# A change to a kernel

A Trainium2 kernel in raw Bass. Each change is traced through the code before it is run; then its result is given, and at the end why.

## The inputs

From the reference program:

~~~python
kernel_name = 'mk_gnn_preln_d2_gnn_r8_0fe3b5'
~~~

The reference program's inputs, by name, type and shape:

~~~text
x: float32 [6250, 64]
src: int32 [200000]
dst: int32 [200000]
edge_attr_64: float32 [200000, 64]
edge_weight: float32 [200000]
L0_gnn_W: float32 [64, 64]
L0_gnn_b: float32 [64]
L1_gnn_W_msg: float32 [128, 64]
L1_gnn_b_msg: float32 [64]
L1_gnn_W_upd: float32 [64, 64]
L1_gnn_b_upd: float32 [64]
L1_gnn_eps: float32 [1]
~~~

## The kernel

This version passes the check below. Parts that the changes do not touch are left out, as marked.

~~~python
import concourse.bass as bass
from concourse import mybir
from contextlib import ExitStack
def two_layer_gnn(
    nc: bass.Bass,
    x: bass.AP,
    src: bass.AP,
    dst: bass.AP,
    edge_attr: bass.AP,
    edge_weight: bass.AP,
    W0: bass.AP,
    b0: bass.AP,
    W_msg: bass.AP,
    b_msg: bass.AP,
    W_upd: bass.AP,
    b_upd: bass.AP,
    eps: bass.AP,
    out: bass.AP,
):
    fp32 = mybir.dt.float32
    i32 = mybir.dt.int32
    u16 = mybir.dt.uint16
# ... lines 23 to 26 left out
    ALU = mybir.AluOpType
    ACT = mybir.ActivationFunctionType
    AX = mybir.AxisListType
    N, D = x.shape
    E = src.shape[0]
    P = 128
    NB = -(-N // P)
    FULL = N // P
    TAIL = N - FULL * P
    KB = 7
    UNITS = NB // KB
    assert UNITS * KB == NB and FULL == NB - 1 and TAIL > 0
    KD = KB * D
    J = 8
    G = P * J
    SLOTS = 4
    NG = -(-E // G)
    NG = -(-NG // SLOTS) * SLOTS
    BODIES = NG // SLOTS
    LAST = NG - 1
    assert (NG - 1) * G < E <= NG * G
    TWICE = NG * G - E
    assert TWICE % J == 0
    WIN = 72
    MAXW = -(-N // WIN)
    DA = D + 1
    HALF = (P, NG - P)
    ROWS2 = (HALF[1] - 1) // 16 * 16
    LN_EPS = 1e-5
    DEG_EPS = 1e-6
    JA = 4
    JH = J - JA
    WT = 10
    KH = 2
    KW = -(-NB // KH)
    WP = 1
    TILES = SLOTS * JA
    COLS = TILES * WT
    RING = 8
    BANKS1 = 4
    GCOLS = JA * WT
    assert KH * KW * WT <= 512 and TILES % RING == 0 and KH * P <= 256 and RING == 2 * JA
    KA = KB
    NA = UNITS
    SPAN = KA * P
    PICKS = 2
    J0 = J - PICKS
    GATHERED = BODIES * JH
    BANKS = (3, 5)
    SPLIT = 2
    ROUND_STEPS = 10 + TILES
    h0_table = nc.dram_tensor("h0_table", (N, D), fp32, kind="Internal").ap()
    p1_table = nc.dram_tensor("p1_table", (N, D), fp32, kind="Internal").ap()
    keys = nc.dram_tensor("keys", (KB, NG, PICKS * P), i16, kind="Internal").ap()
    least = nc.dram_tensor("least", (JA, NG), fp32, kind="Internal").ap()
    QB = (KB + 1) // 2
    BANK = 512
    assert QB * P == BANK and KB * DA <= BANK
    CONSTS = 7
    ctx = ExitStack()
    with ctx:
        def sb(name, shape, dt=fp32):
            return ctx.enter_context(nc.sbuf_tensor(name, shape, dt))
        def sem(name):
            return ctx.enter_context(nc.semaphore(name))
# ... lines 92 to 97 left out
        W1b_sb = sb("W1b_sb", [P, P])
# ... lines 99 to 103 left out
        with nc.sbuf_tensor("adj", [P, KH * KW, COLS], fp32) as adj, \
                nc.sbuf_tensor("hot_p", [P, RING, KH * P], fp32) as hot_p, \
                nc.sbuf_tensor("hot_c", [P, RING, WP, KW * WT], fp32) as hot_c:
# ... lines 107 to 110 left out
        eT = sb("eT", [P, J // 2 * P])
# ... lines 112 to 167 left out
        deg = sb("deg", [P, 2, KB])
        sums_sb = sb("sums_sb", [P, N + WIN])
        idx = sb("idx", [P, SLOTS, J], i32)
        rows = sb("rows", [P, SLOTS, J, DA])
        ea = sb("ea", [P, SLOTS, J * D])
        src_f = ea[:, :, :].rearrange("p s d -> p (s d)").rearrange("p (h e) -> p h e", h=2)
        room = sb("room", [P, 4 * J * D])
        w_raw = room[:, :].rearrange("p (h e) -> p h e", h=2)
        pre = room[:, 0:2 * J * D].rearrange("p (i e) -> p i e", i=2)
        msg = room[:, 2 * J * D:].rearrange("p (i e) -> p i e", i=2)
        hT = room[:, 0:2 * BANK].rearrange("p (i q e) -> p i q e", i=2, q=QB)
        dw = sb("dw", [P, SLOTS, 2, J + 1])
        onehot = sb("onehot", [P, SLOTS * (JH + 1) * WIN])
        hots1 = [onehot[:, i * (JH + 1) * WIN:(i + 1) * (JH + 1) * WIN].rearrange("p (j w) -> p j w", w=WIN)
                 for i in range(SLOTS)]
        spare = h_sb[:, :, :].rearrange("p n d -> p (n d)")
        hots = [onehot[:, i * J * WIN:(i + 1) * J * WIN].rearrange("p (j w) -> p j w", j=J) for i in range(2)]
        hots += [spare[:, i * J * WIN:(i + 1) * J * WIN].rearrange("p (j w) -> p j w", j=J) for i in range(2)]
        msgs = [msg[:, 0, :], msg[:, 1, :]]
        msgs += [spare[:, 2 * J * WIN + i * J * D:2 * J * WIN + (i + 1) * J * D] for i in range(2)]
        wall = room[:, 0:SLOTS * (JH + 1) * DA].rearrange("p (s j f) -> p s j f", s=SLOTS, j=JH + 1)
        wrows = [wall[:, s, :, :] for s in range(SLOTS)]
        tick = sb("tick", [1, SLOTS])
        ps = ctx.enter_context(nc.psum_tensor("ps", [P, 8, 512], fp32))
        psW = [ps[:, 0, 0:WIN], ps[:, 7, 0:WIN]]
        psT = ps[:, 1, :]
        psM = ps[:, 2, :]
        psR = [ps[:, 3:5, :], ps[:, 5:7, :]]
        psU = [ps[:, 1 + i, 0:KB * DA] for i in range(2)]
        psN = [ps[:, 1 + i, 0:KD] for i in range(2)]
        psH = [ps[:, 5 + i, :].rearrange("p (q e) -> p q e", q=QB) for i in range(2)]
        psP = [ps[:, 7 * i, 0:KD] for i in range(2)]
        psS = ps[:, 7, :]
        psG = ps[:, 3, 0:192]
        psC = ps[0:1, 1, 0:2 * P]
        psA = [ps[:, 1 + i, 0:KH * KW * WT] for i in range(BANKS1)]
        psX = ps[:, 5, 0:COLS]
        psL = ps[:, 5, 0:KH * KW * WT]
        psY = ps[:, 6, 0:SLOTS * DA].rearrange("p (s f) -> p s f", f=DA)
        s_w = sem("weights_loaded")
        s_x = [sem(f"x_loaded{u}") for u in range(UNITS)]
        s_src = sem("src_loaded")
        s_dst = sem("dst_loaded")
        s_wt = sem("edge_weight_loaded")
        s_pad = sem("last_block_padded")
# ... lines 213 to 275 left out
        s_win = [sem("window0_summed"), sem("window1_summed")]
        s_acc = [sem("window0_added"), sem("window1_added")]
# ... lines 278 to 280 left out
        s_more_acc = [sem("more_window0_added"), sem("more_window1_added")]
# ... lines 282 to 294 left out
        def unit(t, u):
            return t[:, u * KB:(u + 1) * KB, :]
        def nodes(u):
            return sums_sb[0:D, u * KB * P:(u + 1) * KB * P].rearrange("f (n p) -> f n p", p=P)
        def block_nodes(n):
            return sums_sb[:, n * P:(n + 1) * P]
        @block.sync
        def _(sp):
# ... lines 303 to 309 left out
            def blocks(table, lo, hi):
                return table[lo * P:hi * P, :].rearrange("(n p) d -> p n d", p=P)
            def load_edges(to, a, loaded):
                sp.dma_start(to[:, 0, :], a[0:P * G].rearrange("(r e) -> r e", e=G)).then_inc(loaded, 16)
                sp.dma_start(to[0:ROWS2, 1, :],
                             a[P * G:(P + ROWS2) * G].rearrange("(r e) -> r e", e=G)).then_inc(loaded, 16)
                sp.dma_start(to[ROWS2:HALF[1] - 1, 1, :],
                             a[(P + ROWS2) * G:LAST * G].rearrange("(r e) -> r e", e=G)).then_inc(loaded, 16)
                sp.dma_start(to[HALF[1] - 1:HALF[1], 1, :],
                             a[E - G:E].rearrange("(r e) -> r e", e=G)).then_inc(loaded, 16)
            def load_x(u):
                if u < UNITS - 1:
                    sp.dma_start(unit(x_sb, u), blocks(x, u * KB, (u + 1) * KB)).then_inc(s_x[u], 16)
                else:
                    sp.dma_start(x_sb[:, u * KB:FULL, :], blocks(x, u * KB, FULL)).then_inc(s_x[u], 16)
                    sp.dma_start(x_sb[0:TAIL, FULL, :], x[FULL * P:N, :]).then_inc(s_x[u], 16)
# ... lines 326 to 332 left out
            def store(table, u, done):
                if u < UNITS - 1:
                    sp.dma_start(blocks(table, u * KB, (u + 1) * KB), unit(h_sb, u)).then_inc(done, 16)
                else:
                    sp.dma_start(blocks(table, u * KB, FULL), h_sb[:, u * KB:FULL, :]).then_inc(done, 16)
                    sp.dma_start(table[FULL * P:N, :], h_sb[0:TAIL, FULL, :]).then_inc(done, 16)
            def load_bc(b, q):
                v = keys.rearrange("k g e -> k (g e)")[:, bass.ds((b * SLOTS + q) * (PICKS * P), PICKS * P)]
                sp.dma_start(src_bc[:, q % 2, :, 0:PICKS * P], v.rearrange("(a k) n -> a k n", a=1).to_broadcast(
                    [P, KB, PICKS * P])).then_inc(s_bc[q % 2], 16)
# ... lines 343 to 345 left out
            for half in range(2):
                r = HALF[half]
                sp.wait_ge(s_least, half + 1)
                sp.dma_start(least[:, half * P:half * P + r].rearrange("j g -> g j"),
                             tile_lo[0:r, half, :], allow_slow_non_contiguous=True).then_inc(s_leastw, 16)
            sp.wait_ge(s_leastw, 32)
            sp.dma_start(lo_bc[:, :, :], least.rearrange("(a j) g -> a j g", a=1).to_broadcast(
# ... lines 353 to 368 left out
            for h in range(2):
                sp.dma_start(W1a_sb[h * D:(h + 1) * D, h * D:(h + 1) * D], W_msg[0:D, :]).then_inc(s_w, 16)
                sp.dma_start(W1b_sb[h * D:(h + 1) * D, h * D:(h + 1) * D], W_msg[D:2 * D, :]).then_inc(s_w, 16)
            for h in range(2):
                sp.dma_start(Wu_sb[h * D:(h + 1) * D, :], W_upd).then_inc(s_w, 16)
            sp.dma_start(bu_bc[:, :], b_upd.rearrange("(a n) -> a n", a=1).to_broadcast([P, D])).then_inc(s_w, 16)
            sp.dma_start(eps_sb[:, :], eps.rearrange("(a n) -> a n", a=1).to_broadcast([P, 1])).then_inc(s_w, 16)
            def load_ea(g, s):
                at = E - G if isinstance(g, int) and g == LAST else g * G
                v = edge_attr[bass.ds(at, G), :].rearrange("(j p) d -> p j d", j=J)
                sp.dma_start(ea[:, s, :].rearrange("p (j d) -> p j d", j=J), v).then_inc(s_ea[s], 16)
# ... lines 380 to 382 left out
            def next_bc(b, q):
                sp.wait_ge(s_pick, b * SLOTS + (q - 1))
                load_bc(b, q)
# ... lines 386 to 404 left out
        def _(pool):
# ... lines 406 to 409 left out
            nc.gpsimd.iota(iota_i[:, :], pattern=[[1, KH * P]], base=0, channel_multiplier=0).then_inc(s_const, 1)
            nc.gpsimd.memset(rows[:, :, :, D:DA], 1.0).then_inc(s_const, 1)
            nc.gpsimd.iota(node_i[:, :], pattern=[[0, 1]], base=0,
                           channel_multiplier=1).then_inc(s_const, 1)
# ... lines 414 to 426 left out
                def gathers(turn, tiles):
                    for s in range(SLOTS):
                        pool.wait_ge(s_const, CONSTS)
                        pool.wait_ge(s_idx[s], turn)
                        pool.wait_ge(s_used[s], turn)
                        if s == 0:
                            pool.sem_inc(s_passed, 1)
                        for j in tiles:
                            nc.gpsimd.indirect_dma_start(
                                out=rows[:, s, j, 0:D], out_offset=None, in_=table[:, :],
                                in_offset=bass.IndirectOffsetOnAxis(ap=idx[:, s, j:j + 1].bitcast(u32), axis=0),
                            ).then_inc(s_gat[s], 16)
# ... lines 439 to 442 left out
        def _(act):
            def copy_dw(layer, g, slot):
                if layer == 0:
                    nc.scalar.copy(dw[:, slot, 1, 0:JH].unsqueeze(2), w_tab[:, JA:J, bass.ds(g, 1)])
                    nc.scalar.copy(dw[:, slot, 0, 0:JH + 1].unsqueeze(2),
                                   dst_tab[:, JA:J + 1, bass.ds(g, 1)]).then_inc(s_dw[layer], 1)
                else:
                    nc.scalar.copy(dw[:, slot, 0, 0:J].unsqueeze(2),
                                   dst_tab[:, 0:J, bass.ds(g, 1)]).then_inc(s_dw[layer], 1)
            def copy_scal(g, s):
                nc.scalar.copy(scal[:, s, :, :], adj_tab[:, bass.ds(g, 1), :, :].rearrange(
                    "p g q j -> p (g q) j")).then_inc(s_scal, 1)
            def copy_idx(g, s):
                nc.scalar.copy(idx[:, s, :].unsqueeze(2), src_tab[:, :, bass.ds(g, 1)]).then_inc(s_idx[s], 1)
            def square(layer, u):
                act.wait_ge(s_sub[layer], u + 1)
                if u >= 2:
                    act.wait_ge(s_var[layer], u - 1)
                nc.scalar.activation(sq[:, u % 2, :, :], unit(h_sb, u), ACT.Square).then_inc(s_sq[layer], 1)
            def root(layer, u):
                at = slice(u * KB, (u + 1) * KB)
                act.wait_ge(s_var[layer], u + 1)
                nc.scalar.activation(ln_m[:, 2, at], ln_m[:, 1, at], ACT.Sqrt, bias=ln_eps[:, 0:1],
                                     scale=1.0 / D).then_inc(s_std[layer], 1)
            def high(u):
                nc.scalar.copy(parts[:, 0, :, u, :], unit(h_sb, u)).then_inc(s_hi, 1)
            def take(first, to, done):
                for half in range(2):
                    r = HALF[half]
                    act.wait_ge(s_tr, first + half + 1)
                    for m in range(2):
                        last = nc.scalar.copy(
                            to[:, 4 * m:4 * m + 4, half * P:half * P + r],
                            psR[half][:, m, :].rearrange("p (j g) -> p j g", g=P)[:, :, 0:r])
                    last.then_inc(done, 1)
# ... lines 478 to 501 left out
            def copy_block(b, t):
                act.wait_ge(s_block, b * TILES + (t + 1 + RING))
                nc.scalar.copy(adj[:, :, t * WT:(t + 1) * WT],
                               psA[t % BANKS1].rearrange("p (k w) -> p k w", w=WT)).then_inc(s_adj, 1)
            def copy_blocks(b, s, more):
                for j in range(JA):
                    copy_block(b, s * JA + j)
                if more:
                    act.wait_ge(s_tile, b * TILES + s * JA)
                    copy_scal(b * SLOTS + (s + 3), (s + 3) % SLOTS)
            def copy_sums(b):
                act.wait_ge(s_sumT, b + 1)
                nc.scalar.copy(xs[:, :], psX).then_inc(s_sumTc, 1)
            def hot(layer, b, s):
                act.wait_ge(s_dw[layer], b * SLOTS + (s + 1))
                act.wait_ge(s_done, b * SLOTS + (layer * NG + s + 1))
                for j in range(J):
                    last = nc.scalar.activation(hots[s][:, j, :], iota[:, :], ACT.Abs, scale=-1.0,
                                                bias=dw[:, s, 0, j:j + 1])
                last.then_inc(s_dist[layer], 1)
                act.wait_ge(s_dist[layer], b * SLOTS + (s + 1))
                nc.scalar.activation(hots[s], hots[s], ACT.Relu, scale=-1.0,
                                     bias=1.0).then_inc(s_oh[layer], 1)
            for s in range(SLOTS):
                copy_blocks(0, s, True)
            def weigh(b, s, next_g):
                act.wait_ge(s_gat[s], b * (16 * JH) + 16 * JH)
                copy_idx(next_g, s)
                act.wait_ge(s_dw[0], b * SLOTS + (s + 1))
                act.wait_ge(s_done, b * SLOTS + (s + 1))
                for j in range(JH):
                    last = nc.scalar.activation(wrows[s][:, j, :], rows[:, s, JA + j, :], ACT.Copy,
                                                scale=dw[:, s, 1, j:j + 1])
                last.then_inc(s_used[s], 1)
            def next_dw(b, s):
                act.wait_ge(s_done, b * SLOTS + (s + 1))
                copy_dw(0, b * SLOTS + s, s % SLOTS)
# ... lines 539 to 562 left out
            def copy_hT(v):
                act.wait_ge(s_ht, v + 1)
                if v >= 2:
                    act.wait_ge(s_tab, v - 1)
                    act.wait_ge(s_seed, v - 1)
                nc.scalar.copy(hT[:, v % 2, 0:QB - 1, :], psH[v % 2][:, 0:QB - 1, :])
                nc.scalar.copy(hT[0:D, v % 2, QB - 1, :], psH[v % 2][0:D, QB - 1, :]).then_inc(s_htc, 1)
            def seed(v):
                act.wait_ge(s_htc, v + 1)
                nc.scalar.activation(nodes(v)[:, 0:KB:2, :], hT[0:D, v % 2, :, :], ACT.Copy,
                                     scale=scale1[0:D, 0:1])
                nc.scalar.activation(nodes(v)[:, 1:KB:2, :], hT[D:P, v % 2, 0:QB - 1, :], ACT.Copy,
                                     scale=scale1[D:P, 0:1]).then_inc(s_seed, 1)
            def high_of(u):
                act.wait_ge(s_tabc, u + 1)
                high(u)
# ... lines 579 to 599 left out
            def message(b, s):
                act.wait_ge(s_et, b * SLOTS + (s + 1))
                nc.scalar.copy(eT[:, :], psT[:, :]).then_inc(s_etc, 1)
                hot(1, b, s)
                act.wait_ge(s_used[s], b + (1 + BODIES + 1))
                nc.scalar.activation(msgs[s], pre[:, s % 2, :], ACT.Gelu_apprx_tanh).then_inc(s_msg, 1)
            act.wait_ge(s_tabw[1], (UNITS + 1) * 16)
            act.wait_ge(s_parts, UNITS)
# ... lines 608 to 622 left out
        def _(pe):
            pe.wait_ge(s_const, CONSTS)
            def turn(a, half, to):
                r = HALF[half]
                v = a[0:r, half, :].rearrange("r (j p) -> r j p", j=J)
                for j in range(J):
                    last = nc.tensor.transpose(to[:, j // 4, (j % 4) * P:(j % 4) * P + r],
                                               v[:, j, :], ident[0:r, 0:r])
                last.then_inc(s_tr, 1)
# ... lines 632 to 648 left out
            nc.tensor.matmul(psS[:, 0:NG], ones_row[:, :], row_f[:, 0, :],
                             start=True, stop=True).then_inc(s_base_ps, 1)
            pe.wait_ge(s_wt, 64)
            for half in range(2):
                pe.wait_ge(s_dwt, half + 1)
                turn(w_raw, half, psR[half])
            def picks(b, q):
# ... lines 656 to 669 left out
                last.then_inc(s_picked, 1)
            def block_product(to, one, two):
                for k in range(KH):
                    for i in range(WP):
                        last = nc.tensor.matmul(to[:, k * KW * WT:(k + 1) * KW * WT], one[:, k * P:(k + 1) * P],
                                                two[:, i, :], start=(i == 0), stop=(i == WP - 1))
                return last
            def blocks_of(b, s):
                for j in range(JA):
                    t = s * JA + j
                    pe.wait_ge(s_tile, b * TILES + (t + 1))
                    pe.wait_ge(s_adj, b * TILES + (t + 1))
                    block_product(psA[t % BANKS1], hot_p[:, t % RING, :], hot_c[:, t % RING, :, :]).then_inc(
                        s_block, 1)
            def adjacency_sums(b):
                pe.wait_ge(s_adj, b * TILES + (TILES + BANKS1))
                pe.wait_ge(s_sumTc, b + 1)
                for n in range(NB):
                    h = n % 2 * D
                    last = nc.tensor.matmul(psX[h:h + D, :], h_sb[:, n, :], adj[:, n, :],
                                            start=(n < 2), stop=(n >= NB - 2))
                last.then_inc(s_sumT, 1)
            def sums_back(b):
                pe.wait_ge(s_sumTc, b + 2)
                pe.wait_ge(s_wd, b + 1)
                pe.wait_ge(s_sumc, b + 1)
                for s in range(SLOTS):
                    nc.tensor.matmul(psY[0:GCOLS, s, 0:D], xs[:, s * GCOLS:(s + 1) * GCOLS], eye2[:, :],
                                     start=True, stop=True)
                    last = nc.tensor.matmul(psY[0:GCOLS, s, D:DA],
                                            wd[:, 1, s, :, :].rearrange("p j w -> p (j w)"), ones_col[:, :],
                                            start=True, stop=True)
                last.then_inc(s_sum, 1)
            def further_rounds(b, more):
                with pe.If((more & (1 << SLOTS)) > 0):
                    count = pe.value_load(row_b[0:1, bass.ds(b, 1), 0], min_val=1, max_val=N)
                    before = pe.value_load(row_b[0:1, bass.ds(b, 1), 1], min_val=0, max_val=N * BODIES)
                    pe.wait_ge(s_sumTc, b + 2)
                    pe.sem_inc(s_passed, 1)
                    with pe.Fori(0, count) as i:
                        k = (before + i) * (TILES + 1)
                        for t in range(TILES):
                            pe.wait_ge(s_st, k + (t + 1))
                            block_product(psL, slow_p, slow_c).then_inc(s_sp, 1)
                        pe.wait_ge(s_st, k + (TILES + 1))
                        nc.tensor.matmul(psX[D:DA, :], ones_col[:, :],
                                         slow_wd[:, 1, :, :, :].rearrange("p s j w -> p (s j w)"),
                                         start=True, stop=True)
                        for n in range(NB):
                            last = nc.tensor.matmul(psX[0:D, :], h_sb[:, n, :], adj[:, n, :],
                                                    start=(n == 0), stop=(n == NB - 1))
                        last.then_inc(s_sp, 1)
            def product(layer, s, lhs, width, sets, done):
                n = J if layer else JH + 1
                hot = hots[s] if layer else hots1[s]
                for j in range(n):
                    at = j % sets * width
                    last = nc.tensor.matmul(psW[s % 2][at:at + width, :], lhs(j), hot[:, j, :],
                                            start=(j < sets), stop=(j >= n - sets))
                last.then_inc(done[layer], 1)
            def window(layer, b, s, lhs, width, sets):
                pe.wait_ge(s_oh[layer], b * SLOTS + (s + 1))
                pe.wait_ge(s_acc[layer], b * SLOTS + (s + 1))
                product(layer, s, lhs, width, sets, s_win)
            def more_flags(b):
                return pe.value_load(row_i[0:1, bass.ds(b * SLOTS, 1), 3], min_val=0, max_val=2 ** (SLOTS + 1) - 1)
            def more_windows(layer, b, s, lhs, width, sets, more):
                g = b * SLOTS + s
                with pe.If((more & (1 << s)) > 0):
                    count = pe.value_load(row_i[0:1, bass.ds(g, 1), 1], min_val=1, max_val=MAXW)
                    before = pe.value_load(row_i[0:1, bass.ds(g, 1), 2], min_val=0, max_val=MAXW * NG)
                    with pe.Fori(0, count - 1) as i:
                        pe.wait_ge(s_more_oh[layer], before + i + 1)
                        product(layer, s, lhs, width, sets, s_more_win)
            idle = ident[:, :].bitcast(bf16)
            IDLE = 192
            def busy(n):
                for _ in range(n):
                    nc.tensor.matmul(psG, idle[:, 0:P], idle[:, 0:IDLE], start=True, stop=True)
            pe.wait_ge(s_dwt, 4)
            for s in range(SLOTS):
                blocks_of(0, s)
            adjacency_sums(0)
            def first(b, last_body):
# ... lines 754 to 758 left out
                for s in range(1, SLOTS, 2):
                    if s > 1 and not last_body:
                        blocks_of(b + 1, s - 1)
                    if not last_body:
# ... lines 763 to 765 left out
                    for r in (s - 1, s):
                        if last_body and r == SLOTS - 1:
                            busy(28)
                        pe.wait_ge(s_used[r], b + 2)
# ... lines 770 to 777 left out
            pe.wait_ge(s_done, NG + SLOTS)
            pe.wait_ge(s_acc[0], NG + 2)
            pe.wait_ge(s_w, 16 * 11)
            def sums_product(u, rows_of, W, width, to):
                for k in range(KB):
                    last = nc.tensor.matmul(to[:, k * width:(k + 1) * width], block_nodes(u * KB + k)[0:rows_of, :], W,
                                            start=True, stop=True)
                return last
            for u in range(UNITS + 4):
# ... lines 787 to 791 left out
                if 3 <= u < UNITS + 3:
# ... lines 793 to 796 left out
                    for q in range(QB):
                        w = min(2, KB - 2 * q) * D
                        last = nc.tensor.transpose(psH[v % 2][0:w, q, :],
                                                   unit(h_sb, v)[:, 2 * q:min(2 * q + 2, KB), :].rearrange(
                                                       "p n d -> p (n d)"), ident[:, :])
                    last.then_inc(s_ht, 1)
                if u >= 4:
# ... lines 804 to 807 left out
                    for q in range(QB):
                        w = min(2, KB - 2 * q) * D
                        last = nc.tensor.matmul(psP[v % 2][:, q * P:q * P + w], hT[0:w, v % 2, q, :],
                                                W1a_sb[0:w, 0:w], start=True, stop=True)
                    last.then_inc(s_tab, 1)
            def edge_transpose(b, s, shift):
                slot = (s + shift) % SLOTS
                g = b * SLOTS + (s + shift)
                pe.wait_ge(s_ea[slot], (b + (s + shift) // SLOTS + 1) * 16)
                if shift:
                    pe.wait_ge(s_etc, g)
                for q in range(J // 2):
                    last = nc.tensor.transpose(psT[:, q * P:(q + 1) * P], ea[:, slot, q * P:(q + 1) * P],
                                               ident[:, :])
                last.then_inc(s_et, 1)
            def edge_product(b, s, shift):
                g = b * SLOTS + (s + shift)
                pe.wait_ge(s_etc, g + 1)
                if shift:
                    pe.wait_ge(s_used[s], b + (1 + BODIES + 1))
                for q in range(J // 2):
                    last = nc.tensor.matmul(psM[:, q * P:(q + 1) * P], eT[:, q * P:(q + 1) * P],
                                            W1b_sb[:, :], start=True, stop=True)
                last.then_inc(s_em, 1)
            pe.wait_ge(s_tabc, UNITS)
            edge_transpose(0, 0, 0)
            picks(0, 0)
            edge_product(0, 0, 0)
            def second(b, last_body):
                for s in range(SLOTS):
                    if not (last_body and s == SLOTS - 1):
                        edge_transpose(b, s, 1)
                        picks(b, s + 1)
                    last_group = last_body and s == SLOTS - 1
                    if last_group:
                        pe.wait_ge(s_prow, NG)
                        busy(28)
                    if s % 2:
                        pe.wait_ge(s_msg, b * SLOTS + (s + 1 + 2))
                        for r in (s - 1, s):
                            window(1, b, r, lambda j, r=r: msgs[r][:, j * D:(j + 1) * D], D, 2)
# ... lines 849 to 855 left out
            with pe.Fori(0, BODIES - 1) as b:
                second(b, False)
            second(BODIES - 1, True)
            pe.wait_ge(s_done, 2 * NG + SLOTS)
            pe.wait_ge(s_acc[1], NG + 2)
            for u in range(UNITS):
                if u >= 2:
# ... lines 863 to 866 left out
        def _(dve):
            at = [0, 0]
            def meta(ins):
                at[0] += 1
                ins.then_inc(s_dvm, 1)
                dve.wait_ge(s_dvm, at[0])
            def step(ins):
                at[1] += 1
                ins.then_inc(s_ln, 1)
                dve.wait_ge(s_ln, at[1])
            nc.vector.memset(x_sb[:, FULL, :], 0.0).then_inc(s_pad, 1)
            nc.vector.memset(W1b_sb[:, :], 0.0).then_inc(s_const, 1)
            step(nc.vector.memset(ln_eps[:, :], LN_EPS))
            nc.vector.memset(W1a_sb[:, :], 0.0).then_inc(s_const, 1)
# ... lines 881 to 883 left out
            def m(q, u):
                return ln_m[:, q, u * KB:(u + 1) * KB]
            def mb(q, u):
                return m(q, u).unsqueeze(2).to_broadcast([P, KB, D])
            def centre(layer, u):
                step(nc.vector.tensor_reduce(m(0, u), unit(x_sb, u), AX.X, ALU.add))
                nc.vector.scalar_tensor_tensor(out=unit(h_sb, u), in0=mb(0, u), scalar=-1.0 / D,
                                               in1=unit(x_sb, u), op0=ALU.mult,
                                               op1=ALU.add).then_inc(s_sub[layer], 1)
            def variance(layer, u):
                dve.wait_ge(s_sq[layer], u + 1)
                nc.vector.tensor_reduce(m(1, u), sq[:, u % 2, :, :], AX.X, ALU.add).then_inc(s_var[layer], 1)
            def normed(layer, u):
                dve.wait_ge(s_std[layer], u + 1)
                step(nc.vector.reciprocal(m(3, u), m(2, u)))
                nc.vector.scalar_tensor_tensor(out=unit(h_sb, u), in0=unit(h_sb, u), scalar=0.0,
                                               in1=mb(3, u), op0=ALU.max, op1=ALU.mult).then_inc(s_h[layer], 1)
            def low(u):
                dve.wait_ge(s_hi, u + 1)
                nc.vector.tensor_tensor(parts[:, 1, :, u, :], unit(h_sb, u), parts[:, 0, :, u, :],
                                        ALU.subtract).then_inc(s_parts, 1)
            def highest(out, of):
                meta(nc.vector.tensor_scalar(out, of, 7, None, ALU.logical_shift_right))
                meta(nc.vector.tensor_scalar(out, out, 37, None, ALU.mult))
                meta(nc.vector.tensor_scalar(out, out, 8, None, ALU.logical_shift_right))
            for u in range(UNITS + 2):
                if u < UNITS:
                    dve.wait_ge(s_x[u], 32 if u == UNITS - 1 else 16)
                    centre(0, u)
                if u >= 2:
# ... lines 914 to 929 left out
            for half in range(2):
# ... lines 931 to 933 left out
                nc.vector.scalar_tensor_tensor(out=key[0:r, half, :, :], in0=calc[0:r, :, :], scalar=-float(SPAN),
                                               in1=v, op0=ALU.mult, op1=ALU.add).then_inc(s_key, 1)
                dve.wait_ge(s_key, half + 1)
            dve.wait_ge(s_dstf, 1)
# ... lines 938 to 967 left out
            nc.vector.tensor_tensor_scan(row_f[:, 2, :], row_f[:, 1, :], minus_row[:, :], 0.0,
                                         ALU.add, ALU.add).then_inc(s_rowf, 1)
            dve.wait_ge(s_rowf, 1)
            meta(nc.vector.scalar_tensor_tensor(out=row_f[:, 2, :], in0=row_f[:, 2, :], scalar=1.0,
# ... lines 972 to 1023 left out
            nc.vector.memset(wall[:, :, JH, :], 0.0).then_inc(s_tables, 1)
            def onehots(layer, slot, done):
                to, n = (hots[slot], J) if layer else (hots1[slot], JH + 1)
                nc.vector.tensor_tensor(to, iota[:, :].unsqueeze(1).to_broadcast([P, n, WIN]),
                                        dw[:, slot, 0, 0:n].unsqueeze(2).to_broadcast([P, n, WIN]),
                                        ALU.is_equal).then_inc(done, 1)
            def tile_onehots(one, two, number, done):
                nc.vector.tensor_scalar(one, iota_p[:, :], number(0), None, ALU.is_equal)
                for i in range(WP):
                    last = nc.vector.tensor_scalar(two[:, i, :], iota_c[:, :], number(1), number(2 + i),
                                                   ALU.is_equal, ALU.mult)
                last.then_inc(done, 1)
            def build(b, s):
                dve.wait_ge(s_scal, b * SLOTS + (s + 1))
                for j in range(JA):
                    t = s * JA + j
                    dve.wait_ge(s_block, b * TILES + (t + 1))
                    tile_onehots(hot_p[:, t % RING, :], hot_c[:, t % RING, :, :],
                                 lambda q, j=j, s=s: scal[:, s, q, j:j + 1], s_tile)
            def by_target(to, rel, w, compared, level, done):
                nc.vector.tensor_tensor(to[:, 0, :, :, :], rel.unsqueeze(3).to_broadcast([P, SLOTS, JA, WT]),
                                        iota[:, 0:WT].unsqueeze(1).unsqueeze(1).to_broadcast([P, SLOTS, JA, WT]),
                                        ALU.is_equal).then_inc(compared, 1)
                dve.wait_ge(compared, level)
                nc.vector.tensor_tensor(to[:, 1, :, :, :], to[:, 0, :, :, :],
                                        w.unsqueeze(3).to_broadcast([P, SLOTS, JA, WT]), ALU.mult).then_inc(done, 1)
            def of_body(tab, b):
                return tab[:, 0:JA, bass.ds(b * SLOTS, SLOTS)].rearrange("p j s -> p s j")
            def tile_weights(b):
                by_target(wd, of_body(rel_tab, b), of_body(w_tab, b), s_wdm, b + 1, s_wd)
            def rows_of_sums(b):
                dve.wait_ge(s_sum, b + 1)
                nc.vector.tensor_copy(wall[0:GCOLS, :, JH, :], psY[0:GCOLS, :, :]).then_inc(s_sumc, 1)
            def make_pick(b, q):
                dve.wait_ge(s_bc[q % 2], (b * (SLOTS // 2) + (q // 2 + 1)) * 16)
                nc.vector.tensor_scalar(pick_all[:, q % 2, :].rearrange("p (k e) -> p k e", k=KA),
                                        src_bc[:, q % 2, :, 0:PICKS * P], node_f[:, 0:1], None,
                                        ALU.is_equal).then_inc(s_pick, 1)
            def next_pick(b, q):
                dve.wait_ge(s_picked, b * SLOTS + (q - 1))
                make_pick(b, q)
            def picked_rows(b, q):
                g = b * SLOTS + q
                bank = BANKS[q % 2]
                dve.wait_ge(s_picked, g + 1)
                dve.wait_ge(s_used[q % SLOTS], b + (BODIES + q // SLOTS + 1))
                dve.wait_ge(s_prow, g + 1)
                of = mask[:, bass.ds(g, 1), :, :].rearrange("p g t a -> p (g t) a")
                nc.vector.tensor_tensor(sel[:, :, :, :],
                                        ps[:, bank:bank + PICKS, 0:NA * D].rearrange("p t (a d) -> p t a d", d=D),
                                        of.unsqueeze(3).to_broadcast([P, PICKS, NA, D]), ALU.mult).then_inc(s_sel, 1)
                dve.wait_ge(s_sel, g + 1)
                nc.vector.tensor_reduce(rows[:, q % SLOTS, J0:J, 0:D],
                                        sel[:, :, :, :].rearrange("p t a d -> p t d a"),
                                        AX.X, ALU.add).then_inc(s_prow, 1)
            def more_flags(b):
                return dve.value_load(row_i[0:1, bass.ds(b * SLOTS, 1), 3], min_val=0, max_val=2 ** (SLOTS + 1) - 1)
            def base_of(b, s):
                return dve.value_load(row_i[0:1, bass.ds(b * SLOTS + s, 1), 0], min_val=0, max_val=N - 1)
            def sums(layer, b, s, width, base, more):
                g = b * SLOTS + s
                par = s % 2
                dve.wait_ge(s_win[layer], b * SLOTS + (s + 1))
                dve.wait_ge(s_acc[layer], b * SLOTS + (s + 2))
                to = sums_sb[0:width, bass.ds(base, WIN)]
                nc.vector.tensor_tensor(to, to, psW[par][0:width, :], ALU.add).then_inc(s_acc[layer], 1)
                with dve.If((more & (1 << s)) > 0):
                    count = dve.value_load(row_i[0:1, bass.ds(g, 1), 1], min_val=1, max_val=MAXW)
                    before = dve.value_load(row_i[0:1, bass.ds(g, 1), 2], min_val=0, max_val=MAXW * NG)
                    dve.wait_ge(s_acc[layer], b * SLOTS + (s + 3))
                    dve.sem_inc(s_passed, 1)
                    with dve.Fori(0, count - 1) as i:
                        k = before + i + 1
                        n = J if layer else JH + 1
                        nc.vector.tensor_scalar_add(dw[:, s, 0, 0:n], dw[:, s, 0, 0:n],
                                                    -float(WIN)).then_inc(s_more_dw[layer], 1)
                        dve.wait_ge(s_more_dw[layer], k)
                        onehots(layer, s, s_more_oh[layer])
                        dve.wait_ge(s_more_win[layer], k)
                        at_node = nc.s_assert_within(base + i * WIN + WIN, 0, N - 1, skip_runtime_bounds_check_because=(
                            "a group has just enough windows to reach its greatest target, which is below N"))
                        to = sums_sb[0:width, bass.ds(at_node, WIN)]
                        nc.vector.tensor_tensor(to, to, psW[par][0:width, :], ALU.add).then_inc(s_more_acc[layer], 1)
                        dve.wait_ge(s_more_acc[layer], k)
                nc.vector.memset(tick[:, s:s + 1], 0.0).then_inc(s_done, 1)
            def further_rounds(b, more):
                with dve.If((more & (1 << SLOTS)) > 0):
                    count = dve.value_load(row_b[0:1, bass.ds(b, 1), 0], min_val=1, max_val=N)
                    before = dve.value_load(row_b[0:1, bass.ds(b, 1), 1], min_val=0, max_val=N * BODIES)
                    with dve.Fori(0, count) as i:
                        done = before + i
                        base, steps = done * ROUND_STEPS, [0]
                        def one(ins):
                            steps[0] += 1
                            ins.then_inc(s_sv, 1)
                            dve.wait_ge(s_sv, base + steps[0])
                            dve.sem_inc(s_passed, 1)
                        rel = of_body(rel_tab, b)
                        at = lo_row[:, :, bass.ds(b * SLOTS, SLOTS)].rearrange("p j s -> p s j")
                        one(nc.vector.tensor_scalar_add(rel, rel, -float(WT)))
                        one(nc.vector.tensor_tensor(slow[:, 0, :, :], of_body(a_tab, b), rel, ALU.add))
                        one(nc.vector.tensor_scalar(slow[:, 1, :, :], rel, WT - 0.5, None, ALU.is_lt))
                        one(nc.vector.scalar_tensor_tensor(out=slow[:, 2, :, :], in0=rel, scalar=-0.5,
                                                           in1=slow[:, 1, :, :], op0=ALU.is_gt, op1=ALU.mult))
                        one(nc.vector.tensor_copy(slow_scal[:, :, :, :], adj_tab[:, bass.ds(b * SLOTS, SLOTS), :, :]))
                        one(nc.vector.tensor_tensor(slow_scal[:, :, 1, :], slow[:, 0, :, :], slow[:, 2, :, :],
                                                    ALU.mult))
                        by_target(slow_wd, rel, of_body(w_tab, b), s_sv, base + (steps[0] + 1), s_sv)
                        steps[0] += 2
                        dve.wait_ge(s_sv, base + steps[0])
                        dve.sem_inc(s_passed, 1)
                        one(nc.vector.tensor_scalar(at, at, float(WT), float(N - 1), ALU.add, ALU.min))
                        one(nc.vector.tensor_copy(slow_at[:, :, :], at))
                        for t in range(TILES):
                            s, j = t // JA, t % JA
                            tile_onehots(slow_p[:, :], slow_c[:, :, :],
                                         lambda q, j=j, s=s: slow_scal[:, s, q, j:j + 1], s_st)
                            dve.wait_ge(s_sp, done * (TILES + 1) + (t + 1))
                            last = nc.vector.tensor_copy(adj[:, :, t * WT:(t + 1) * WT],
                                                         psL.rearrange("p (k w) -> p k w", w=WT))
                        last.then_inc(s_st, 1)
                        dve.wait_ge(s_sp, (done + 1) * (TILES + 1))
                        dve.sem_inc(s_passed, 1)
                        for t in range(TILES):
                            to = dve.value_load(slow_at[0:1, t // JA, t % JA:t % JA + 1], min_val=0, max_val=N - 1)
                            to = sums_sb[0:DA, bass.ds(to, WT)]
                            one(nc.vector.tensor_tensor(to, to, psX[0:DA, t * WT:(t + 1) * WT], ALU.add))
                        assert steps[0] == ROUND_STEPS
# ... lines 1152 to 1164 left out
            def next_build(b, s):
                build(b + s // SLOTS, s % SLOTS)
# ... lines 1167 to 1194 left out
            def residual(u):
                dve.wait_ge(s_agg, u + 1)
                agg = psU[u % 2].rearrange("p (n f) -> p n f", f=DA)
                step(nc.vector.tensor_scalar_add(deg[:, 0, :], agg[:, :, D], DEG_EPS))
                step(nc.vector.reciprocal(deg[:, 1, :], deg[:, 0, :]))
                step(nc.vector.tensor_tensor(unit(h_sb, u), agg[:, :, 0:D],
                                             deg[:, 1, :].unsqueeze(2).to_broadcast([P, KB, D]), ALU.mult))
                nc.vector.scalar_tensor_tensor(out=unit(x_sb, u), in0=unit(h_sb, u), scalar=0.0, in1=unit(x_sb, u),
                                               op0=ALU.max, op1=ALU.add).then_inc(s_x1, 1)
                dve.wait_ge(s_x1, u + 1)
            def table_rows(u):
                dve.wait_ge(s_tab, u + 1)
                nc.vector.tensor_tensor(unit(h_sb, u), psP[u % 2].rearrange("p (n d) -> p n d", d=D),
                                        bm_bc[:, :].unsqueeze(1).to_broadcast([P, KB, D]), ALU.add).then_inc(s_tabc, 1)
            dve.wait_ge(s_w, 16 * 11)
            nc.vector.tensor_scalar_add(scale1[:, :], eps_sb[:, :], 1.0).then_inc(s_scale, 1)
# ... lines 1211 to 1217 left out
                if 1 <= u <= UNITS:
                    variance(1, u - 1)
                if u >= 4:
                    table_rows(u - 4)
                if u >= UNITS + 2:
                    low(u - (UNITS + 2))
            for u in range(2, UNITS):
                low(u)
            dve.wait_ge(s_seed, UNITS)
            dve.wait_ge(s_cleared, 1)
            def message_sum(b, s, shift):
                slot = (s + shift) % SLOTS
                g = b * SLOTS + (s + shift)
                dve.wait_ge(s_em, g + 1)
                dve.wait_ge(s_gat[slot], 16 * GATHERED
                            + (b + (s + shift) // SLOTS + 1) * (16 * J0))
                dve.wait_ge(s_prow, g + 2)
                dve.wait_ge(s_msg, g + 1)
                nc.vector.tensor_tensor(pre[:, slot % 2, :].rearrange("p (j d) -> p j d", d=D),
                                        psM.rearrange("p (j d) -> p j d", d=D), rows[:, slot, :, 0:D],
                                        ALU.add).then_inc(s_used[slot], 1)
            picked_rows(0, 0)
            message_sum(0, 0, 0)
            def second(b, last_body):
                for s in range(SLOTS):
                    if not last_body or s < 2:
                        next_pick(b, s + 2)
                    if s == 0:
                        more = more_flags(b)
                    if s % 2 == 0:
                        even = base_of(b, s)
                    else:
                        odd = base_of(b, s)
                    if not (last_body and s == SLOTS - 1):
                        picked_rows(b, s + 1)
                        message_sum(b, s, 1)
                    if s % 2:
                        sums(1, b, s - 1, P, even, more)
                        sums(1, b, s, P, odd, more)
            with dve.Fori(0, BODIES - 1) as b:
                second(b, False)
            second(BODIES - 1, True)
            for u in range(UNITS + 1):
                if u < UNITS:
                    dve.wait_ge(s_fin_mm, u + 1)
                    nc.vector.tensor_tensor(unit(h_sb, u), psN[u % 2].rearrange("p (n d) -> p n d", d=D),
                                            bu_bc[:, :].unsqueeze(1).to_broadcast([P, KB, D]),
                                            ALU.add).then_inc(s_fin_b, 1)
                if u:
                    dve.wait_ge(s_fin_g, u)
                    nc.vector.tensor_tensor(unit(h_sb, u - 1), unit(h_sb, u - 1), unit(x_sb, u - 1),
                                            ALU.add).then_inc(s_fin, 1)
_INS = ["x", "src", "dst", "edge_attr_64", "edge_weight", "L0_gnn_W", "L0_gnn_b", "L1_gnn_W_msg",
        "L1_gnn_b_msg", "L1_gnn_W_upd", "L1_gnn_b_upd", "L1_gnn_eps"]
_OUTS = [((6250, 64), "float32")]
def kernel(**inputs):
# ... lines 1274 to 1279 left out
    for name in _INS:
        a = _np.ascontiguousarray(inputs[name])
        arrays[f"in_{name}_dram"] = a
        args.append(nc.dram_tensor(f"in_{name}_dram", a.shape, _mybir.dt.from_np(a.dtype), kind="ExternalInput").ap())
    for i, (shape, dtype) in enumerate(_OUTS):
        dt = _mybir.dt.from_np(_np.dtype(dtype))
        args.append(nc.dram_tensor(f"out_{i}_dram", shape, dt, kind="ExternalOutput").ap())
# ... lines 1287 to 1291 left out
~~~

## The check

Each version is built for the chip and then run in the instruction-level simulator with its race detector on. The run must end, and the outputs must be finite and agree with the reference within bounds. A version can fail by a data race, a semaphore race, a deadlock, NaN or inf, wrong values, a read of memory that it has not written, or a refusal by the build. The simulator fills memory that was never written with NaN and refuses most reads of bytes that still belong to an earlier tile.

## Change 1, to the kernel above

~~~diff
--- before.py
+++ after.py
@@ -190,8 +190,10 @@
         tick = sb("tick", [1, SLOTS])
         ps = ctx.enter_context(nc.psum_tensor("ps", [P, 8, 512], fp32))
         psW = [ps[:, 0, 0:WIN], ps[:, 7, 0:WIN]]
+        psW2 = [ps[:, 0, i * (BANK // 2):i * (BANK // 2) + WIN] for i in range(2)]
         psT = ps[:, 1, :]
-        psM = ps[:, 2, :]
+        psM = [ps[:, 2, 0:BANK // 2], ps[:, 7, 0:BANK // 2]]
+        psM2 = ps[:, 2:8:5, 0:BANK // 2].rearrange("p h (q d) -> p q h d", d=D)
         psR = [ps[:, 3:5, :], ps[:, 5:7, :]]
         psU = [ps[:, 1 + i, 0:KB * DA] for i in range(2)]
         psN = [ps[:, 1 + i, 0:KD] for i in range(2)]
@@ -724,7 +726,8 @@
                 hot = hots[s] if layer else hots1[s]
                 for j in range(n):
                     at = j % sets * width
-                    last = nc.tensor.matmul(psW[s % 2][at:at + width, :], lhs(j), hot[:, j, :],
+                    to = (psW2 if layer else psW)[s % 2][at:at + width, :]
+                    last = nc.tensor.matmul(to, lhs(j), hot[:, j, :],
                                             start=(j < sets), stop=(j >= n - sets))
                 last.then_inc(done[layer], 1)
             def window(layer, b, s, lhs, width, sets):
@@ -826,8 +829,10 @@
                 if shift:
                     pe.wait_ge(s_used[s], b + (1 + BODIES + 1))
                 for q in range(J // 2):
-                    last = nc.tensor.matmul(psM[:, q * P:(q + 1) * P], eT[:, q * P:(q + 1) * P],
-                                            W1b_sb[:, :], start=True, stop=True)
+                    for h in range(2):
+                        at = slice(h * D, (h + 1) * D)
+                        last = nc.tensor.matmul(psM[h][:, q * D:(q + 1) * D], eT[at, q * P:(q + 1) * P],
+                                                W1b_sb[at, at], start=True, stop=True)
                 last.then_inc(s_em, 1)
             pe.wait_ge(s_tabc, UNITS)
             edge_transpose(0, 0, 0)
@@ -1086,7 +1091,8 @@
                 dve.wait_ge(s_win[layer], b * SLOTS + (s + 1))
                 dve.wait_ge(s_acc[layer], b * SLOTS + (s + 2))
                 to = sums_sb[0:width, bass.ds(base, WIN)]
-                nc.vector.tensor_tensor(to, to, psW[par][0:width, :], ALU.add).then_inc(s_acc[layer], 1)
+                summed = (psW2 if layer else psW)[par][0:width, :]
+                nc.vector.tensor_tensor(to, to, summed, ALU.add).then_inc(s_acc[layer], 1)
                 with dve.If((more & (1 << s)) > 0):
                     count = dve.value_load(row_i[0:1, bass.ds(g, 1), 1], min_val=1, max_val=MAXW)
                     before = dve.value_load(row_i[0:1, bass.ds(g, 1), 2], min_val=0, max_val=MAXW * NG)
@@ -1103,7 +1109,7 @@
                         at_node = nc.s_assert_within(base + i * WIN + WIN, 0, N - 1, skip_runtime_bounds_check_because=(
                             "a group has just enough windows to reach its greatest target, which is below N"))
                         to = sums_sb[0:width, bass.ds(at_node, WIN)]
-                        nc.vector.tensor_tensor(to, to, psW[par][0:width, :], ALU.add).then_inc(s_more_acc[layer], 1)
+                        nc.vector.tensor_tensor(to, to, summed, ALU.add).then_inc(s_more_acc[layer], 1)
                         dve.wait_ge(s_more_acc[layer], k)
                 nc.vector.memset(tick[:, s:s + 1], 0.0).then_inc(s_done, 1)
             def further_rounds(b, more):
@@ -1233,8 +1239,8 @@
                             + (b + (s + shift) // SLOTS + 1) * (16 * J0))
                 dve.wait_ge(s_prow, g + 2)
                 dve.wait_ge(s_msg, g + 1)
-                nc.vector.tensor_tensor(pre[:, slot % 2, :].rearrange("p (j d) -> p j d", d=D),
-                                        psM.rearrange("p (j d) -> p j d", d=D), rows[:, slot, :, 0:D],
+                nc.vector.tensor_tensor(pre[:, slot % 2, :].rearrange("p (q h d) -> p q h d", h=2, d=D), psM2,
+                                        rows[:, slot, :, 0:D].rearrange("p (q h) d -> p q h d", h=2),
                                         ALU.add).then_inc(s_used[slot], 1)
             picked_rows(0, 0)
             message_sum(0, 0, 0)
~~~

### Trace

1. Hunks in order.
- Hunk 1 adds `psW2`, two windows in bank 0 at columns 0:72 and 256:328. `psM` becomes two half banks, bank 2 and bank 7, columns 0:256. `psM2` is a view of banks 2 and 7 (`2:8:5`) as "p q h d".
- Hunk 2: `product` writes `psW2[s % 2]` for layer 1; layer 0 keeps `psW`.
- Hunk 3: `edge_product` issues 8 matmuls with K = D, in place of 4 with K = P; `s_em` stays on the last.
- Hunks 4 and 5: `sums` reads `summed`, which is `psW2[par]` for layer 1, in the main add and in the extra-window add.
- Hunk 6: `message_sum` reads `psM2` with 4-D views of `pre` and `rows`.
- No semaphore, wait or increment is added or removed.

2. Sizes. D = 64 from `_OUTS`, BANK = 512, WIN = 72, J = 8, SLOTS = 4. `psW2[0]` is bytes 0..287 of bank 0 and `psW2[1]` is bytes 1024..1311 of bank 0. Both names are used inside functions that run after `BANK` is defined, and the list itself follows `BANK = 512`.

3. Does `edge_product` compute the same values? `eT[:, q*128:(q+1)*128]` is the transpose of `ea[:, slot, q*128:(q+1)*128]`. Its partitions 0:64 hold the features of tile j = 2q and partitions 64:128 those of j = 2q+1. For h = 0, `eT[0:64, ...]` meets `W1b_sb[0:64, 0:64]`; for h = 1, `eT[64:128, ...]` meets `W1b_sb[64:128, 64:128]`. Both blocks are filled by the `W_msg[D:2 * D, :]` DMAs. The output is [128, 64] at columns q*64, so q = 3 ends at column 256. The start partitions of lhsT and rhs agree (0 and 0, 64 and 64). The values match the old block-diagonal product.

4. Do the two row tiles collide? h = 0 and h = 1 use different row tiles. The Trainium skill, "PSUM — Partial Sum Buffer", states that different row tiles may not write one bank at the same time. Here h = 0 writes bank 2 and h = 1 writes bank 7, so the banks differ and that rule is met. Each matmul has `start=True, stop=True`, so clearing the bits of the bank loses no partial sum.

5. Layout of `message_sum`. `psM2[p, q, h, d]` is bank 2+5h, column q*64+d, which is tile j = 2q+h. `pre` as "(q h d)" and `rows` as "(q h) d" give the same j. The shape is [128, 4, 2, 64], three free dimensions. The h step is 5*512 = 2560 elements inside one partition row of 4096, well under the 16-bit step limit. One input is in PSUM and one in SBUF, which is legal. Every byte read is written by the eight matmuls before `s_em`.

6. Is bank 7 free for `psM[1]` in the second phase? Its earlier users are `psW[1]` (layer 0), `psS` and `psP[1]`. TensorE has passed `pe.wait_ge(s_acc[0], NG + 2)` and `pe.wait_ge(s_tabc, UNITS)` before `edge_product(0, 0, 0)`, which orders the reads of `psW[1]` and `psP[1]`. The reader of `psS` is in left-out lines. Within the loop, `edge_product` with shift 1 waits `s_used[s] >= b + BODIES + 2`, the increment of the `message_sum` of the previous group, which read banks 2 and 7. `message_sum` waits `s_em >= g + 1`. Bank 7 therefore alternates between writer and reader exactly as bank 2 does, and layer 1 windows have left it.

7. Accumulation bits in bank 0. Layer 1 has width 64 and sets 2: j = 0 starts partitions 0:64, j = 1 starts 64:128, and j = 2..7 accumulate. The window for r = s then starts in the same bank and quadrants. By the PSUM page a start clears the bits, not the data, over the whole bank. Matmuls complete in program order, so the r = s-1 group is finished by then, and its data at columns 0:72 survives. The extra windows also begin with `start=True`. The values hold.

8. Does TensorE write bank 0 while VectorE reads it? The semaphore `s_acc[1]` starts from a preset in left-out lines. `pe.wait_ge(s_acc[1], NG + 2)` after NG adds fixes that preset at 2. Window g waits `s_acc >= g + 1`, which means g-1 adds are done, those of groups 0..g-2. That protects a buffer used two groups earlier, and it does not cover group g-1.

9. First trip, b = 0, s = 1. TensorE passes `pe.wait_ge(s_msg, 4)`, then runs `window` for r = 0: it waits `s_oh[1] >= 1` and `s_acc[1] >= 1` (met by the preset), writes columns 0:72, and increments `s_win[1]` to 1. VectorE in `sums(1, 0, 0, ...)` waits `s_win[1] >= 1` and `s_acc[1] >= 2` (preset), then reads `psW2[0][0:128, :]`. TensorE goes on to `window` for r = 1. It waits `s_oh[1] >= 2`, an increment from ScalarE's `hot`, which depends on `s_dw` and a level of `s_done` from earlier slots, not on the add for group 0. It also waits `s_acc[1] >= 2`, already met. It then writes columns 256:328 of bank 0 on partitions 0:128. No wait on either side orders these eight matmuls with the VectorE read of group 0. Before the change the two accesses fell in banks 0 and 7.

10. Is a different column range enough? The PSUM page states that two engines on one bank and quadrant collide even at disjoint columns, and that PSUM must be guarded by bank and quadrant. The read covers all four quadrants and the writes cover all four. The conflict stands.

11. Middle and last trips. For b = 5, s = 3, window g = 23 waits `s_acc[1] >= 24`, which covers adds through group 21, while the add for group 22 is free to run. The reverse pairing also exists: window g = 24 waits `s_acc[1] >= 25`, covering adds through 22 but not 23. Whether another wait chains that one is not settled by the printed lines. In the last body, g = NG-1 waits for NG, leaving the add for NG-2 unordered.

12. Lines 849 to 855 of `second`, which follow the first `window` call, are left out, as are parts of `first`, `kernel` and `picks`; they are not guessed at, and the diff adds no wait there.

13. Weighing. The arithmetic, layout, operand legality and bank 7 all close; no wait count changes, so no deadlock or semaphore race arises. One fault remains: the two layer 1 windows share bank 0, while the waits in `window` and `sums` still allow one group's matmuls to be unordered with the previous group's add, from the first pair onward. The forecast is a PSUM bank conflict reported as a data race. The residual doubt is the left-out lines and whether the detector works by bank.

Verdict before the run: it fails with a data race (chance of passing: 17 in 100).

### Result

The version failed with a data race.

~~~text
PsumBankConflict: PSUM bank conflict (core 0): DVE READ(ps) and the earlier PE WRITE(ps) both use PSUM bank 0, partitions 0-31, and nothing orders them: the earlier instruction is PE instruction #15076 and engine DVE is only synchronized with PE instructions through #15069.
Prior Instruction I-3791 :  PE Matmult out=[dt.float32@ps_set+256:[[4096, 64], [1, 72]]] in=[dt.float32@h_sb_set+1008:[[3136, 128], [1, 72]], dt.float32@h_sb_set+2048:[[3136, 128], [1, 64]]] start_tensor_calc=False stop_tensor_calc=True tile_size=(128, 64) tile_position=(0, 0) 
Current Instruction I-7847 : DVE TensorTensor out=[dt.float32@sums_sb_set:R[DVE_tmp_7850][[6322, 128], [1, 72]]] in=[dt.float32@sums_sb_set:R[DVE_tmp_7850][[6322, 128], [1, 72]], dt.float32@ps_set:[[4096, 128], [1, 72]]] op=AluOpType.add  update:S[window1_added]++1
~~~

## Trying a fix

Steps 9 and 11 found this. `ps_set+256` with `h_sb_set+1008` and `+2048` is `window` for s = 3, j = 6, #15076; the DVE read at column 0 adds group 2. #15069 ends window 2. Window 3 must wait for that add.

~~~diff
--- before.py
+++ after.py
@@ -733,5 +733,5 @@
             def window(layer, b, s, lhs, width, sets):
                 pe.wait_ge(s_oh[layer], b * SLOTS + (s + 1))
-                pe.wait_ge(s_acc[layer], b * SLOTS + (s + 1))
+                pe.wait_ge(s_acc[layer], b * SLOTS + (s + 1 + layer))
                 product(layer, s, lhs, width, sets, s_win)
             def more_flags(b):
@@ -1257,8 +1257,9 @@
                     if not (last_body and s == SLOTS - 1):
                         picked_rows(b, s + 1)
-                        message_sum(b, s, 1)
                     if s % 2:
                         sums(1, b, s - 1, P, even, more)
                         sums(1, b, s, P, odd, more)
+                    if not (last_body and s == SLOTS - 1):
+                        message_sum(b, s, 1)
             with dve.Fori(0, BODIES - 1) as b:
                 second(b, False)
~~~

With preset 2, waiting for g + 2 covers the add of g - 1. Alone it would deadlock: that add followed `message_sum`, whose `edge_product` likely comes after both windows, so the adds now go first. Across pairs, `s_msg` already follows the earlier adds through `message_sum`. The risk is left-out order: extra windows before `edge_product`, or a left-out wait needing the old order. The printed waits make a pass likely. Chance of passing: 85 in 100.

The patched version passed the check.

The run confirms a cure, though not on a chip: each layer 1 window now waits for the previous group's main add. Even windows likely had that order already. `message_sum` loses its place ahead of the adds. Neither hunk was tested alone; the deadlock guess rests on lines 849 to 855. The first risk named was none: extra windows before `edge_product` would stall the old order, in which VectorE waits in `message_sum`, and not the new one. "adds group 2" is false: it is slot 2, likely of the last body, where ordering that pair alone would likely do.

## Why change 1 failed

What decides is which bank and quadrant two engines use, not which columns; the message shows it, and the Trainium skill states it in "PSUM — Partial Sum Buffer". Before the change the same waits sufficed, because `psW` kept the two windows in banks 0 and 7. On a chip, an overlap raises `PSUM_COLLISION` and colliding reads mostly return wrong data (not run).

The trace in hindsight. Steps 8 and 10 gave the mechanism, and the last sentence of step 11 likely names the reported pair, groups NG-2 and NG-1. The claim of steps 9 and 13 that the first pair is unordered is not borne out: the message names a slot 3 window, and nothing was reported for slots 0 and 1.

Step 9 overlooked that VectorE runs `message_sum(b, s, 1)`, with its wait `dve.wait_ge(s_em, g + 1)`, before the two `sums` calls. The matching `edge_product` call is not among the printed lines of `second`, so it lies in lines 849 to 855, after the `window` call. That chain likely ordered every pair, including the b = 5 pair of step 11, except slots 2 and 3 of the last body, where `message_sum` is skipped.

The result settles one doubt of step 13, since the detector works by bank. It also shows that the left-out lines do not order the reported pair, though they likely order the earlier ones.

Step 11 left window 24 against add 23 open. The printed `s_msg` wait likely chains it through `message_sum`. The patched version also orders it directly, and it puts the odd window's order in every body into the `s_acc` wait, no longer into the place of `message_sum`. Step 8's preset of 2 was inferred from the printed `pe.wait_ge(s_acc[1], NG + 2)`; the run is consistent with it.

To carry over. When two alternating PSUM buffers are moved from separate banks into one bank, recount every producer and consumer wait by bank and quadrant, in the last trip too, where a skipped call can take an ordering with it. A wait that reaches back two groups does not separate one group's read from the next group's matmuls; with separate banks it did not have to.
